# A change to a kernel

A Trainium2 kernel in raw Bass. Each change is traced through the code before it is run; then its result is given, and at the end why.

## The inputs

The reference program's inputs, by name, type and shape:

~~~text
L0_attn_x: float32 [8, 512, 512]
L0_attn_W: float32 [512, 512]
L0_attn_target_W: float32 [512, 512]
L0_attn_delta_W: float32 [512, 512]
L0_ffn_W_syn: float32 [2048, 512]
L0_ffn_b_syn: float32 [2048]
L0_ffn_W_out: float32 [512, 2048]
L0_ffn_b_out: float32 [512]
L0_ffn_gamma: float32 [512]
L0_ffn_beta: float32 [512]
~~~

## The kernel

This version passes the check below.

~~~python
import concourse.bass as bass
from concourse import mybir
from contextlib import ExitStack
FP32 = mybir.dt.float32
FP16 = mybir.dt.float16
I32 = mybir.dt.int32
ALU = mybir.AluOpType
ACT = mybir.ActivationFunctionType
AX = mybir.AxisListType.X
P = 128
TOK, D, N = 4096, 512, 2048
TILES = TOK // P
PAIRS = TILES // 2
KD = D // P
KN = N // P
QB = 4
HALF = N // 2
NZ = 256
BANK = 512
TOPK = max(1, int(N * (1.0 - 0.9)))
LN_EPS = 1e-5
H_LIMIT = 16384.0
X_SCALE = 512.0
U_SCALE = X_SCALE * X_SCALE
VAR_EPS = LN_EPS * X_SCALE * X_SCALE
SS_SCALE = 1.0 / D ** 3
ROUNDS = 5
SPREAD = 1.2945
MIDDLE = TOPK - 4.5
SIGN_MID = 2 * MIDDLE - N
SLOPE = 0.9 / (2 * N * 0.1755)
DAMP = 0.4
GATE = 8.5
LOWEST = -3.0e38
EARLY, BETWEEN = 30, 8
L_SEL, L_MM3, L_LN2, L_OUT = 2, 3, 4, 4
A_X, A_LN1, A_MM1 = 1, 3, 3
LAST = TILES - 1 + L_OUT
ZS, XS, OS = 6, 8, 3
TAIL = 4
def live(t):
    return 0 <= t < TILES
def upto(t):
    return min(max(t + 1, 0), TILES)
def postln_kernel(nc, x, xT, wT, dwT, w_synT, b_syn, w_outT, b_out, gamma, beta, out):
    ctx = ExitStack()
    with ctx:
        def sb(name, shape, dt=FP32):
            return ctx.enter_context(nc.sbuf_tensor(name, shape, dt))
        def pb(name, shape, dt=FP32):
            return ctx.enter_context(nc.psum_tensor(name, shape, dt))
        def sem(name):
            return ctx.enter_context(nc.semaphore(name))
        def wait(eng, s, value):
            if value > 0:
                eng.wait_ge(s, value)
        t_syn = sb("t_syn", [P, KD, N], FP16)
        t_out = sb("t_out", [P, KN, D], FP16)
        weff = sb("weff", [P, KD, D])
        bias_z = sb("bias_z", [P, N])
        vecs = sb("vecs", [P, 3, D])
        bout_s, gamma_s, beta_s = vecs[:, 0, :], vecs[:, 1, :], vecs[:, 2, :]
        ones = sb("ones", [P, P])
        place = sb("place", [P, 8])
        cst = sb("cst", [P, 4])
        xT_sb = sb("xT_sb", [P, 2, KD, 2 * P])
        x1s = sb("x1s", [P, XS, D])
        x1b = sb("x1b", [P, 2, D])
        x1g = sb("x1g", [P, 2, D])
        xh = sb("xh", [P, 2, 2, D], FP16)
        xhT = sb("xhT", [P, 2, 2 * KD, P], FP16)
        z_sb = sb("z_sb", [P, ZS, N])
        w_sb = sb("w_sb", [P, N])
        hh = sb("hh", [P, 2, 2, N], FP16)
        hT = sb("hT", [P, 2, 2, KN, P], FP16)
        junk = sb("junk", [P, 2, N], FP16)
        junk_ln = sb("junk_ln", [P, 3, D], FP16)
        y_sb = sb("y_sb", [P, 2, D])
        sums = sb("sums", [P, 2, 2])
        nmean = sb("nmean", [P, 2, 2])
        ss = sb("ss", [P, 2, 3])
        var = sb("var", [P, 2, 3])
        rs = sb("rs", [P, 2, 3])
        b3 = sb("b3", [P, 2])
        t_col = sb("t_col", [P, 2, ROUNDS])
        base = sb("base", [P, 2])
        slope = sb("slope", [P, 2, ROUNDS])
        dev = sb("dev", [P, 2, ROUNDS])
        signs = sb("signs", [P, 2, ROUNDS])
        tmp = sb("tmp", [P, 4])
        start = sb("start", [P, 5])
        m8 = sb("m8", [P, 2, 8])
        pick = sb("pick", [P, 2, 8])
        thr = sb("thr", [P, 2])
        hit = sb("hit", [P, 2])
        ok = sb("ok", [P, 2])
        flag = sb("flag", [1, 1], I32)
        psyn = sb("psyn", [P, KD + 1])
        nsyn = sb("nsyn", [P, 1])
        pout = sb("pout", [P, KD])
        wsum = sb("wsum", [P, KD])
        wmean = sb("wmean", [P, KD])
        part = sb("part", [P, 3])
        part_out = sb("part_out", [P, 1])
        sc = sb("sc", [P, 20])
        b_in = sb("b_in", [P, KN])
        b_sq = sb("b_sq", [P, KN])
        z_ps = pb("z_ps", [P, 2, HALF])
        u_ps = pb("u_ps", [P, BANK])
        o_ps = [pb(f"o_ps{k}", [P, BANK]) for k in range(OS)]
        neg_syn = hT[:, 0, 0, :, :].rearrange("p k t -> p (k t)")
        neg_out = hT[:, 1, 1, :, :].rearrange("p k t -> p (k t)")
        side = [hT[:, j, 1 - j, 8 * k:8 * (k + 1), :].rearrange("p k t -> p (k t)") for j in range(2) for k in range(2)]
        syn_in = [z_sb[:, k, :] for k in range(KD)]
        out_in = [hh[:, k, :, :].rearrange("p h n -> p (h n)").bitcast(FP32) for k in range(2)] + \
                 [z_sb[:, KD + k, :] for k in range(2)]
        dw_in = w_sb[:, :].rearrange("p (k n) -> p k n", k=KD)
        ident = y_sb[:, 0, 0:P]
        x_loaded = [sem(f"x_loaded{j}") for j in range(2)]
        weff_loaded = [sem(f"weff_loaded{h}") for h in range(2)]
        syn_loaded = [sem(f"syn_loaded{k}") for k in range(KD)]
        out_loaded = [sem(f"out_loaded{k}") for k in range(KD)]
        vec_loaded = sem("vec_loaded")
        bsyn_loaded = sem("bsyn_loaded")
        b_loaded = sem("b_loaded")
        stored = [sem(f"stored{j}") for j in range(2)]
        pool_setup = sem("pool_setup")
        consts_made = sem("consts_made")
        weff_made = sem("weff_made")
        vecs_made = sem("vecs_made")
        abs_summed = sem("abs_summed")
        nnz_summed = sem("nnz_summed")
        part_summed = sem("part_summed")
        sums_ready = sem("sums_ready")
        scaled = sem("scaled")
        over = sem("over")
        t_syn_made = sem("t_syn_made")
        t_out_made = sem("t_out_made")
        setup_step = sem("setup_step")
        b_norm2 = sem("b_norm2")
        b_norm = sem("b_norm")
        sigma_var = sem("sigma_var")
        sigma_step = sem("sigma_step")
        u_ready = sem("u_ready")
        sq_done = [sem(f"sq_done{k}") for k in range(3)]
        r_mean = sem("r_mean")
        v_mean = sem("v_mean")
        ln_var = sem("ln_var")
        rs_ready = sem("rs_ready")
        b3_ready = sem("b3_ready")
        x1_ready = sem("x1_ready")
        x_hi = sem("x_hi")
        x_lo = sem("x_lo")
        xT_done = [sem(f"xT_done{j}") for j in range(2)]
        z_ready = sem("z_ready")
        z_evac = sem("z_evac")
        counted = sem("counted")
        t_first = sem("t_first")
        base_made = sem("base_made")
        t_second = sem("t_second")
        update_step = sem("update_step")
        updated = [sem(f"updated{r}") for r in (2, 3)]
        masked = sem("masked")
        max8_done = sem("max8_done")
        thr_made = sem("thr_made")
        selected = sem("selected")
        flag_ready = sem("flag_ready")
        flag_read = sem("flag_read")
        h_made = sem("h_made")
        h_hi = sem("h_hi")
        h_lo = sem("h_lo")
        hiT = [[sem(f"hiT{j}{i}") for i in range(j + 1)] for j in range(2)]
        loT = [[sem(f"loT{j}{i}") for i in range(j + 1)] for j in range(2)]
        x1b_made = sem("x1b_made")
        x1g_made = sem("x1g_made")
        m3_done = sem("m3_done")
        r_made = sem("r_made")
        centred = sem("centred")
        v_made = sem("v_made")
        y_ready = sem("y_ready")
        def ln_no(s):
            return s + A_LN1 + 1
        def count_no(t, r):
            s = t + (r == ROUNDS - 1)
            whole = 4 * upto(s - 1) + upto(s - 2)
            order = [0] * live(s) + [4] * live(s - 1) + [1, 2, 3] * live(s)
            if s == 1:
                order = [0, 1, 4, 2, 3]
            return whole + order.index(r) + 1
        def parts(t):
            return [slice(0, HALF), slice(HALF, N)] if t == TILES - 1 else [slice(0, N)]
        def chunks(cut):
            return slice(cut.start // P, cut.stop // P)
        def flag_at(t):
            if t < OS:
                return o_ps[t][0:1, 0:1]
            return z_ps[0:1, 1, 0:1]
        block = ctx.enter_context(nc.Block())
        @block.sync
        def _(sp):
            xT_v = xT.rearrange("(k p) t -> p k t", p=P)
            out_v = out.rearrange("(t p) d -> p t d", p=P)
            syn_v = w_synT.rearrange("(k p) n -> p k n", p=P)
            outw_v = w_outT.rearrange("(k p) d -> p k d", p=P)
            def load(pair):
                j = pair % 2
                wait(sp, u_ready, 2 * pair - 2)
                sp.dma_start(xT_sb[:, j, :, :], xT_v[:, :, pair * 2 * P:(pair + 1) * 2 * P]).then_inc(x_loaded[j], 16)
            def load_out(k):
                dst = out_in[k].rearrange("p (c d) -> p c d", d=D)
                sp.dma_start(dst, outw_v[:, QB * k:QB * (k + 1), :]).then_inc(out_loaded[k], 16)
            wT_v, dwT_v = (a.rearrange("(k p) n -> p k n", p=P) for a in (wT, dwT))
            for h in range(2):
                sp.dma_start(weff[:, 2 * h:2 * h + 2, :], wT_v[:, 2 * h:2 * h + 2, :]).then_inc(weff_loaded[h], 16)
                sp.dma_start(dw_in[:, 2 * h:2 * h + 2, :], dwT_v[:, 2 * h:2 * h + 2, :]).then_inc(weff_loaded[h], 16)
            load(0)
            sp.dma_start(b_in[:, :], b_syn.rearrange("(p a) -> p a", p=P)).then_inc(b_loaded, 16)
            for k in range(KD):
                sp.dma_start(syn_in[k], syn_v[:, k, :]).then_inc(syn_loaded[k], 16)
            def transpose_x(t):
                j = t % 2
                sp.wait_ge(x_hi, t + 1)
                sp.wait_ge(x_lo, t + 1)
                wait(sp, z_ready, 2 * t - 2)
                sp.dma_start_transpose(out=xhT[:, j, :, :], in_=xh[:, j, :, :].rearrange("p h d -> p (h d)"))\
                    .then_inc(xT_done[j], 16)
            def transpose_hi(t):
                j = t % 2
                for i, cut in enumerate(parts(t)):
                    sp.wait_ge(h_hi, t + 1 + i)
                    wait(sp, m3_done, t - 1)
                    sp.dma_start_transpose(out=hT[:, j, 0, chunks(cut), :], in_=hh[:, j, 0, cut]).then_inc(hiT[j][i], 16)
            def transpose_lo(t):
                j = t % 2
                for i, cut in enumerate(parts(t)):
                    sp.wait_ge(h_lo, t + 1 + i)
                    wait(sp, m3_done, t - 1)
                    sp.dma_start_transpose(out=hT[:, j, 1, chunks(cut), :], in_=hh[:, j, 1, cut]).then_inc(loT[j][i], 16)
            def store(t):
                j = t % 2
                sp.wait_ge(y_ready, t + 1)
                sp.dma_start(out_v[:, t:t + 1, :], y_sb[:, j:j + 1, :]).then_inc(stored[j], 16)
            transpose_x(0)
            sp.dma_start(bias_z[:, :], b_syn.rearrange("(a n) -> a n", a=1).broadcast_to([P, N]))\
                .then_inc(bsyn_loaded, 16)
            load(1)
            load_out(0)
            load_out(1)
            load_out(2)
            transpose_x(1)
            load_out(3)
            for k, src in enumerate((b_out, gamma, beta)):
                sp.dma_start(vecs[:, k, :], src.rearrange("(a n) -> a n", a=1).broadcast_to([P, D])).then_inc(vec_loaded, 16)
            load(2)
            for s in range(1, LAST + 2):
                if s % 2 and (s + 5) // 2 < PAIRS:
                    load((s + 5) // 2)
                if live(s + A_X):
                    transpose_x(s + A_X)
                if live(s - L_SEL):
                    transpose_hi(s - L_SEL)
                    transpose_lo(s - L_SEL)
                if live(s - 1 - L_OUT):
                    store(s - 1 - L_OUT)
            for j in range(2):
                sp.wait_ge(stored[j], 16 * (TILES // 2))
        @block.gpsimd
        def _(pool):
            g = nc.gpsimd
            made = 0
            for ap, value in ((ident, 0.0), (ones[:, :], 1.0), (cst[:, 0:3], -0.5), (cst[:, 3:4], 0.5),
                              (sums[:, :, :], 0.0), (ss[:, :, :], 0.0), (nmean[:, :, :], 0.0)):
                g.memset(ap, value).then_inc(pool_setup, 1)
                made += 1
            for k in range(8):
                g.memset(place[:, k:k + 1], float(N - 2 * (TOPK - 1 - k))).then_inc(pool_setup, 1)
                made += 1
            pool.wait_ge(pool_setup, made)
            g.affine_select(out=ident, in_=ident, compare_op=ALU.not_equal, fill=1.0, base=0,
                            pattern=[[-1, P]], channel_multiplier=1).then_inc(consts_made, 1)
            pool.wait_ge(consts_made, 1)
            def bias_norm():
                pool.wait_ge(b_norm2, 1)
                g.tensor_tensor(sc[:, 3:4], sc[:, 16:17], cst[:, 3:4], ALU.pow).then_inc(b_norm, 1)
            def sigma():
                pool.wait_ge(sigma_var, 1)
                g.tensor_tensor(start[:, 0:1], sc[:, 14:15], cst[:, 3:4], ALU.pow).then_inc(sigma_step, 1)
                pool.wait_ge(sigma_step, 1)
                g.tensor_scalar(start[:, 1:2], start[:, 0:1], SPREAD, sc[:, 17:18], ALU.mult, ALU.add).then_inc(sigma_step, 1)
                g.tensor_scalar(start[:, 2:3], start[:, 0:1], -SLOPE, None, ALU.mult).then_inc(sigma_step, 1)
                pool.wait_ge(sigma_step, 3)
                g.tensor_scalar(start[:, 3:4], start[:, 2:3], SIGN_MID, start[:, 1:2], ALU.mult, ALU.add).then_inc(sigma_step, 1)
                g.tensor_scalar(start[:, 4:5], start[:, 2:3], SIGN_MID, None, ALU.mult).then_inc(sigma_step, 1)
                pool.wait_ge(sigma_step, 5)
            def mean_r(t):
                pool.wait_ge(r_made, t + 1)
                wait(pool, centred, t - 1)
                g.tensor_scalar(nmean[:, 0, t % 2:t % 2 + 1], sums[:, 0, t % 2:t % 2 + 1], -1.0 / D, None, ALU.mult)\
                    .then_inc(r_mean, 1)
            def mean_v(t):
                pool.wait_ge(v_made, t + 1)
                wait(pool, b3_ready, t - 1)
                g.tensor_scalar(nmean[:, 1, t % 2:t % 2 + 1], sums[:, 1, t % 2:t % 2 + 1], -1.0 / D, None, ALU.mult)\
                    .then_inc(v_mean, 1)
            def scales(s):
                j, a, l, e = s % 2, s + A_LN1, s - L_MM3, s - L_OUT
                wait(pool, sq_done[0], upto(a))
                wait(pool, sq_done[1], upto(l))
                wait(pool, sq_done[2], upto(e))
                g.tensor_scalar(var[:, j, :], ss[:, j, :], SS_SCALE, VAR_EPS, ALU.mult, ALU.add).then_inc(ln_var, 1)
                pool.wait_ge(ln_var, ln_no(s))
                g.tensor_tensor(rs[:, j, :], var[:, j, :], cst[:, 0:3], ALU.pow).then_inc(rs_ready, 1)
                if live(e):
                    pool.wait_ge(rs_ready, ln_no(s))
                    pool.wait_ge(v_mean, e + 1)
                    g.tensor_tensor(b3[:, j:j + 1], nmean[:, 1, e % 2:e % 2 + 1], rs[:, j, 2:3], ALU.mult).then_inc(b3_ready, 1)
            def add_bout(t):
                pool.wait_ge(x1_ready, t + 1)
                wait(pool, r_made, t - 1)
                g.tensor_tensor(x1b[:, t % 2, :], x1s[:, t % XS, :], bout_s, ALU.add).then_inc(x1b_made, 1)
            def add_beta(t):
                wait(pool, v_made, t - 1)
                g.tensor_tensor(x1g[:, t % 2, :], x1s[:, t % XS, :], beta_s, ALU.add).then_inc(x1g_made, 1)
            steps_made = [0]
            def step(ins):
                steps_made[0] += 1
                ins.then_inc(update_step, 1)
                return steps_made[0]
            def second_base(t):
                pool.wait_ge(t_first, t + 1)
                g.tensor_tensor(base[:, t % 2:t % 2 + 1], t_col[:, t % 2, 1:2], start[:, 4:5], ALU.add).then_inc(base_made, 1)
            def update(t, r):
                j = t % 2
                signed, new, old = signs[:, j, r:r + 1], dev[:, j, r:r + 1], dev[:, j, r - 1:r]
                before = slope[:, j, r - 1:r] if r > 2 else start[:, 2:3]
                q = [tmp[:, k:k + 1] for k in range(4)]
                if r == 2:
                    pool.wait_ge(counted, count_no(t, 1))
                    made_old = step(g.tensor_scalar(old, signs[:, j, r - 1:r], SIGN_MID, None, ALU.add))
                    pool.wait_ge(update_step, made_old)
                pool.wait_ge(counted, count_no(t, r))
                crossed = step(g.tensor_scalar(q[0], signed, SIGN_MID, old, ALU.add, ALU.mult))
                made_dev = step(g.tensor_scalar(new, signed, SIGN_MID, None, ALU.add))
                pool.wait_ge(update_step, crossed)
                damp = step(g.tensor_scalar(q[1], q[0], 0.0, -DAMP, ALU.is_lt, ALU.mult))
                move = new
                if r == ROUNDS - 2:
                    pool.wait_ge(update_step, made_dev)
                    squared = step(g.tensor_scalar(q[2], new, new, None, ALU.mult))
                pool.wait_ge(update_step, damp)
                damped = step(g.tensor_scalar(slope[:, j, r:r + 1], q[1], before, before, ALU.mult, ALU.add))
                if r == ROUNDS - 2:
                    pool.wait_ge(update_step, squared)
                    move = q[3]
                    far = step(g.tensor_scalar(move, q[2], GATE ** 2, new, ALU.is_gt, ALU.mult))
                    pool.wait_ge(update_step, far)
                    wait(pool, selected, t - 1)
                else:
                    pool.wait_ge(t_second, t + 1)
                    pool.wait_ge(update_step, damped)
                g.tensor_scalar(t_col[:, j, r + 1:r + 2], move, slope[:, j, r:r + 1], t_col[:, j, r:r + 1],
                                ALU.mult, ALU.add).then_inc(updated[r - 2], 1)
                pool.wait_ge(updated[r - 2], t + 1)
            scales(-3)
            scales(-2)
            bias_norm()
            sigma()
            scales(-1)
            for s in range(LAST + 1):
                l, e = s - L_MM3, s - L_OUT
                if s > TILES and live(l):
                    add_beta(l)
                if live(l):
                    mean_r(l)
                if live(s):
                    second_base(s)
                if live(l + 1):
                    if l + 1 == 0:
                        pool.wait_ge(vecs_made, 1)
                    add_bout(l + 1)
                if live(s + A_LN1) or live(l) or live(e):
                    scales(s)
                if s <= TILES and live(l):
                    add_beta(l)
                if live(s):
                    update(s, 2)
                if live(l):
                    mean_v(l)
                if live(s):
                    update(s, 3)
        @block.scalar
        def _(act):
            a_ = nc.scalar
            def sum_syn(k, i, n):
                act.wait_ge(syn_loaded[k], 16)
                wait(act, abs_summed, i - 1)
                a_.activation(junk[:, i % 2, 0:n], syn_in[k][:, 0:n], ACT.Abs, accum_out=psyn[:, k:k + 1]).then_inc(abs_summed, 1)
            def sign_syn(i):
                c, k = divmod(i, KD)
                act.wait_ge(scaled, 1)
                wait(act, t_syn_made, i - 3)
                a_.activation(side[i % 4], syn_in[k][:, c * HALF:(c + 1) * HALF], ACT.Sign, bias=sc[:, 2:3])\
                    .then_inc(over, 1)
            def sum_out(k):
                act.wait_ge(out_loaded[k], 16)
                act.wait_ge(nnz_summed, 1)
                act.wait_ge(abs_summed, 2 + k)
                a_.activation(junk[:, k % 2, :], out_in[k], ACT.Abs, accum_out=pout[:, k:k + 1]).then_inc(abs_summed, 1)
            def sum_nnz():
                act.wait_ge(t_syn_made, KD)
                act.wait_ge(abs_summed, 2)
                a_.activation(junk[:, 0, 0:KD * NZ].rearrange("p (k n) -> p k n", k=KD), t_syn[:, :, 0:NZ], ACT.Square,
                              accum_out=nsyn[:, :]).then_inc(nnz_summed, 1)
            def square1(s, t):
                act.wait_ge(u_ready, t + 1)
                wait(act, ln_var, ln_no(s - 2))
                wait(act, sq_done[0], t)
                a_.activation(junk_ln[:, 0, :], u_ps[:, :], ACT.Square, scale=D / X_SCALE,
                              accum_out=ss[:, s % 2, 0:1]).then_inc(sq_done[0], 1)
            def square2(s, t):
                act.wait_ge(r_made, t + 1)
                wait(act, ln_var, ln_no(s - 2))
                wait(act, sq_done[1], t)
                a_.activation(junk_ln[:, 1, :], o_ps[t % OS][:, :], ACT.Square, bias=sums[:, 0, t % 2:t % 2 + 1], scale=-float(D),
                              accum_out=ss[:, s % 2, 1:2]).then_inc(sq_done[1], 1)
            def square3(s, t):
                act.wait_ge(v_made, t + 1)
                wait(act, ln_var, ln_no(s - 2))
                wait(act, sq_done[2], t)
                a_.activation(junk_ln[:, 2, :], o_ps[t % OS][:, :], ACT.Square, bias=sums[:, 1, t % 2:t % 2 + 1], scale=-float(D),
                              accum_out=ss[:, s % 2, 2:3]).then_inc(sq_done[2], 1)
            def count(t, r):
                j = t % 2
                if r == 0:
                    act.wait_ge(z_evac, 2 * t + 2)
                    act.wait_ge(sigma_step, 5)
                    act.wait_ge(nnz_summed, 1)
                    act.wait_ge(abs_summed, 4)
                    at = start[:, 1:2]
                else:
                    at = t_col[:, j, r:r + 1]
                    if r == 1:
                        act.wait_ge(t_first, t + 1)
                    elif r == 2:
                        act.wait_ge(t_second, t + 1)
                    else:
                        act.wait_ge(updated[r - 3], t + 1)
                    if r == ROUNDS - 1:
                        wait(act, selected, t - 1)
                n = count_no(t, r)
                wait(act, counted, n - 2)
                a_.activation(junk[:, n % 2, :], z_sb[:, t % ZS, :], ACT.Sign, bias=at, scale=-1.0,
                              accum_out=signs[:, j, r:r + 1]).then_inc(counted, 1)
            def first_step(t):
                act.wait_ge(counted, count_no(t, 0))
                a_.activation(t_col[:, t % 2, 1:2], signs[:, t % 2, 0:1], ACT.Identity,
                              bias=start[:, 3:4], scale=start[:, 2:3]).then_inc(t_first, 1)
            def second_step(t):
                act.wait_ge(counted, count_no(t, 1))
                act.wait_ge(base_made, t + 1)
                a_.activation(t_col[:, t % 2, 2:3], signs[:, t % 2, 1:2], ACT.Identity,
                              bias=base[:, t % 2:t % 2 + 1], scale=start[:, 2:3]).then_inc(t_second, 1)
            def ln1_out(s, t):
                act.wait_ge(rs_ready, ln_no(s))
                wait(act, x1g_made, t - XS + 1)
                a_.activation(x1s[:, t % XS, :], u_ps[:, :], ACT.Copy, scale=rs[:, s % 2, 0:1]).then_inc(x1_ready, 1)
            def hi_x(t):
                act.wait_ge(x1_ready, t + 1)
                wait(act, xT_done[t % 2], 16 * (t // 2))
                a_.activation(xh[:, t % 2, 0, :], x1s[:, t % XS, :], ACT.Copy).then_inc(x_hi, 1)
            def ln3_out(s, t):
                act.wait_ge(b3_ready, t + 1)
                wait(act, stored[t % 2], 16 * (t // 2))
                a_.activation(y_sb[:, t % 2, :], o_ps[t % OS][:, :], ACT.Identity, bias=b3[:, s % 2:s % 2 + 1],
                              scale=rs[:, s % 2, 2:3]).then_inc(y_ready, 1)
            def hi_h(t):
                wait(act, h_lo, t - 1)
                wait(act, hiT[t % 2][0], 16 * (t // 2))
                for i, cut in enumerate(parts(t)):
                    act.wait_ge(h_made, t + 1 + i)
                    a_.activation(hh[:, t % 2, 0, cut], z_sb[:, t % ZS, cut], ACT.Copy, scale=sc[:, 6:7]).then_inc(h_hi, 1)
            square1(-3, 0)
            ln1_out(-3, 0)
            hi_x(0)
            sum_syn(2, 0, N)
            sum_syn(3, 1, HALF)
            square1(-2, 1)
            sign_syn(0)
            sign_syn(1)
            sign_syn(2)
            ln1_out(-2, 1)
            hi_x(1)
            sign_syn(3)
            sign_syn(4)
            sum_nnz()
            for i in range(5, 8):
                sign_syn(i)
            sum_out(0)
            square1(-1, 2)
            sum_out(1)
            count(0, 0)
            first_step(0)
            ln1_out(-1, 2)
            hi_x(2)
            count(0, 1)
            second_step(0)
            square1(0, 3)
            count(0, 2)
            ln1_out(0, 3)
            count(0, 3)
            hi_x(3)
            for s in range(1, LAST + 1):
                l, e, a = s - L_MM3, s - L_OUT, s + A_LN1
                if live(s):
                    count(s, 0)
                if live(s):
                    first_step(s)
                if live(a):
                    square1(s, a)
                if s == TILES:
                    count(s - 1, 4)
                if live(l):
                    square2(s, l)
                if live(s - 1) and 1 < s < TILES:
                    count(s - 1, 4)
                if live(s):
                    count(s, 1)
                    second_step(s)
                if s == 1:
                    count(0, 4)
                if live(s):
                    count(s, 2)
                if live(a):
                    ln1_out(s, a)
                if live(s - 1):
                    hi_h(s - 1)
                if live(s):
                    count(s, 3)
                if live(a):
                    hi_x(a)
                if live(e):
                    ln3_out(s, e)
                if live(l):
                    square3(s + 1, l)
        @block.vector
        def _(dve):
            v = nc.vector
            nstep = [0]
            def link(ins):
                nstep[0] += 1
                ins.then_inc(setup_step, 1)
                dve.wait_ge(setup_step, nstep[0])
            def syn_weights(i):
                c, k = divmod(i, KD)
                below_lo = neg_syn[:, (i % 2) * HALF:(i % 2 + 1) * HALF]
                wait(dve, t_syn_made, i - 1)
                link(v.tensor_scalar(below_lo, syn_in[k][:, c * HALF:(c + 1) * HALF], sc[:, 2:3], -1.0, ALU.is_lt, ALU.mult))
                dve.wait_ge(over, i + 1)
                v.tensor_tensor(t_syn[:, k, c * HALF:(c + 1) * HALF], side[i % 4], below_lo, ALU.max).then_inc(t_syn_made, 1)
            def first_weights(h):
                ks = range(2 * h, 2 * h + 2)
                dve.wait_ge(weff_loaded[h], 32)
                for k in ks:
                    v.scalar_tensor_tensor(weff[:, k, :], weff[:, k, :], 1.0, dw_in[:, k, :], ALU.mult, ALU.add,
                                           accum_out=wsum[:, k:k + 1]).then_inc(setup_step, 1)
                nstep[0] += 2
                dve.wait_ge(setup_step, nstep[0])
                dve.wait_ge(consts_made, 1)
                for k in ks:
                    at = weff[:, k, k * P:(k + 1) * P]
                    v.tensor_tensor(at, at, ident, ALU.add).then_inc(setup_step, 1)
                nstep[0] += 2
                link(v.tensor_scalar(wmean[:, 2 * h:2 * h + 2], wsum[:, 2 * h:2 * h + 2], 1.0, -U_SCALE / D, ALU.add, ALU.mult))
                for k in ks:
                    v.tensor_scalar(weff[:, k, :], weff[:, k, :], U_SCALE, wmean[:, k:k + 1], ALU.mult, ALU.add)\
                        .then_inc(weff_made, 1)
            def sum_syn(k, n0, i):
                dve.wait_ge(syn_loaded[k], 16)
                src = syn_in[k][:, n0:N]
                link(v.scalar_tensor_tensor(w_sb[:, n0:N], src, -1.0, src, ALU.mult, ALU.max, accum_out=psyn[:, i:i + 1]))
            def first_sums():
                dve.wait_ge(b_loaded, 16)
                v.tensor_reduce(part[:, 1:2], b_in[:, :], AX, ALU.add).then_inc(setup_step, 1)
                nstep[0] += 1
                link(v.tensor_tensor(b_sq[:, :], b_in[:, :], b_in[:, :], ALU.mult))
                link(v.tensor_reduce(part[:, 2:3], b_sq[:, :], AX, ALU.add))
            def syn_scale():
                dve.wait_ge(abs_summed, 2)
                v.tensor_reduce(part[:, 0:1], psyn[:, :], AX, ALU.add).then_inc(part_summed, 1)
                dve.wait_ge(sums_ready, 1)
                link(v.tensor_scalar(sc[:, 0:1], o_ps[0][:, 0:1], 1.0 / (N * D), None, ALU.mult))
                link(v.tensor_scalar(sc[:, 1:2], sc[:, 0:1], 1e-8, 0.5, ALU.add, ALU.mult))
                v.tensor_scalar(sc[:, 2:3], sc[:, 1:2], -1.0, None, ALU.mult).then_inc(scaled, 1)
                dve.wait_ge(scaled, 1)
                v.tensor_copy(sc[:, 16:17], o_ps[0][:, 2:3]).then_inc(b_norm2, 1)
                link(v.tensor_scalar(sc[:, 17:18], o_ps[0][:, 1:2], 1.0 / N, None, ALU.mult))
            def scaling():
                dve.wait_ge(b_norm, 1)
                link(v.scalar_tensor_tensor(sc[:, 4:5], sc[:, 0:1], float(D), sc[:, 3:4], ALU.mult, ALU.add))
                link(v.tensor_scalar(sc[:, 4:5], sc[:, 4:5], 1e-20, None, ALU.max))
                link(v.tensor_scalar(sc[:, 5:6].bitcast(I32), sc[:, 4:5].bitcast(I32), 0x7F800000, None,
                                     ALU.bitwise_and))
                link(v.reciprocal(sc[:, 6:7], sc[:, 5:6]))
                link(v.tensor_scalar(sc[:, 6:7], sc[:, 6:7], H_LIMIT, None, ALU.mult))
            def spread():
                v.tensor_scalar(sc[:, 7:8], sc[:, 0:1], 1.0 / X_SCALE, None, ALU.mult).then_inc(setup_step, 1)
                v.tensor_scalar(sc[:, 12:13], sc[:, 16:17], 1.0 / N, None, ALU.mult).then_inc(setup_step, 1)
                v.tensor_scalar(sc[:, 13:14], sc[:, 17:18], sc[:, 17:18], None, ALU.mult).then_inc(setup_step, 1)
                v.tensor_scalar(sc[:, 15:16], sc[:, 0:1], sc[:, 0:1], 1.0 / NZ, ALU.mult, ALU.mult).then_inc(setup_step, 1)
                nstep[0] += 4
                dve.wait_ge(setup_step, nstep[0])
                link(v.tensor_tensor(sc[:, 12:13], sc[:, 12:13], sc[:, 13:14], ALU.subtract))
                link(v.tensor_scalar(sc[:, 12:13], sc[:, 12:13], 0.0, None, ALU.max))
            def spread_out():
                dve.wait_ge(sums_ready, 2)
                v.scalar_tensor_tensor(sc[:, 14:15], o_ps[1][:, 0:1], sc[:, 15:16], sc[:, 12:13], ALU.mult, ALU.add)\
                    .then_inc(sigma_var, 1)
            def sum_out(k):
                dve.wait_ge(out_loaded[k], 16)
                link(v.scalar_tensor_tensor(w_sb[:, :], out_in[k], -1.0, out_in[k], ALU.mult, ALU.max,
                                            accum_out=pout[:, k:k + 1]))
            def out_part():
                dve.wait_ge(abs_summed, 4)
                v.tensor_reduce(part_out[:, :], pout[:, :], AX, ALU.add).then_inc(part_summed, 1)
            def out_scale():
                dve.wait_ge(sums_ready, 3)
                link(v.tensor_scalar(sc[:, 8:9], o_ps[2][:, 0:1], 1.0 / (N * D), None, ALU.mult))
                link(v.tensor_scalar(sc[:, 9:10], sc[:, 8:9], 1e-8, 0.5, ALU.add, ALU.mult))
                link(v.tensor_scalar(sc[:, 10:11], sc[:, 9:10], -1.0, None, ALU.mult))
                link(v.tensor_scalar(sc[:, 11:12], sc[:, 5:6], sc[:, 8:9], X_SCALE / H_LIMIT, ALU.mult, ALU.mult))
            def out_weights(k):
                wait(dve, t_out_made, k)
                link(v.tensor_scalar(neg_out, out_in[k], sc[:, 10:11], None, ALU.is_lt))
                v.scalar_tensor_tensor(t_out[:, QB * k:QB * (k + 1), :].rearrange("p c d -> p (c d)"), out_in[k],
                                       sc[:, 9:10], neg_out, ALU.is_gt, ALU.subtract).then_inc(t_out_made, 1)
            def scale_vecs():
                dve.wait_ge(vec_loaded, 48)
                v.tensor_scalar(vecs[:, :, :], vecs[:, :, :], X_SCALE, None, ALU.mult).then_inc(vecs_made, 1)
            def lo_h(t):
                j = t % 2
                wait(dve, loT[j][0], 16 * (t // 2))
                for i, cut in enumerate(parts(t)):
                    dve.wait_ge(h_hi, t + 1 + i)
                    v.scalar_tensor_tensor(hh[:, j, 1, cut], z_sb[:, t % ZS, cut], sc[:, 6:7], hh[:, j, 0, cut], ALU.mult,
                                           ALU.subtract).then_inc(h_lo, 1)
            def below(t):
                dve.wait_ge(updated[-1], t + 1)
                wait(dve, max8_done, t)
                z = z_sb[:, t % ZS, :]
                v.scalar_tensor_tensor(w_sb[:, :], z, t_col[:, t % 2, ROUNDS - 1:ROUNDS], z, ALU.is_le, ALU.mult)\
                    .then_inc(masked, 1)
            def top8(t):
                dve.wait_ge(masked, t + 1)
                v.max(out=m8[:, t % 2, :], in_=w_sb[:, :]).then_inc(max8_done, 1)
            def select(t):
                j = t % 2
                said = signs[:, j, ROUNDS - 1:ROUNDS]
                dve.wait_ge(max8_done, t + 1)
                dve.wait_ge(counted, count_no(t, 4))
                v.tensor_scalar(pick[:, j, :], place[:, :], said, None, ALU.is_equal, ALU.add,
                                accum_out=hit[:, j:j + 1]).then_inc(thr_made, 1)
                dve.wait_ge(thr_made, 2 * t + 1)
                v.scalar_tensor_tensor(ok[:, j:j + 1], m8[:, j, 0:1], t_col[:, j, ROUNDS - 1:ROUNDS], hit[:, j:j + 1],
                                       ALU.is_lt, ALU.mult).then_inc(selected, 1)
                v.scalar_tensor_tensor(pick[:, j, :], place[:, :], said, m8[:, j, :],
                                       ALU.is_equal, ALU.mult, accum_out=thr[:, j:j + 1]).then_inc(thr_made, 1)
            def evac(t, c):
                dve.wait_ge(z_ready, 2 * t + c + 1)
                if t == 0:
                    dve.wait_ge(bsyn_loaded, 16)
                if c == 0:
                    wait(dve, h_lo, t - ZS + 1)
                if t == KD:
                    dve.wait_ge(t_out_made, KD)
                v.scalar_tensor_tensor(z_sb[:, t % ZS, c * HALF:(c + 1) * HALF], z_ps[:, c, :], sc[:, 7:8],
                                       bias_z[:, c * HALF:(c + 1) * HALF], ALU.mult, ALU.add).then_inc(z_evac, 1)
            def lo_x(t):
                j = t % 2
                dve.wait_ge(x_hi, t + 1)
                wait(dve, xT_done[j], 16 * (t // 2))
                v.tensor_tensor(xh[:, j, 1, :], x1s[:, t % XS, :], xh[:, j, 0, :], ALU.subtract).then_inc(x_lo, 1)
            def general(t):
                j = t % 2
                dve.wait_ge(flag_ready, t + 1)
                v.tensor_copy(flag[:, :], flag_at(t)).then_inc(flag_read, 1)
                dve.wait_ge(flag_read, t + 1)
                good = dve.value_load(flag[0:1, 0:1], min_val=0, max_val=P)
                with dve.If(good != P):
                    v.tensor_copy(w_sb[:, :], z_sb[:, t % ZS, :])
                    dve.drain()
                    full, last = divmod(TOPK - 1, 8)
                    with dve.Fori(0, full):
                        v.max(out=m8[:, j, :], in_=w_sb[:, :])
                        dve.drain()
                        v.match_replace(out=w_sb[:, :], in_to_replace=m8[:, j, :], in_values=w_sb[:, :],
                                        imm_value=LOWEST)
                        dve.drain()
                    v.max(out=m8[:, j, :], in_=w_sb[:, :])
                    dve.drain()
                    v.tensor_scalar(thr[:, j:j + 1], m8[:, j, last:last + 1], 0.0, None, ALU.max)
                    dve.drain()
            def hidden(t):
                dve.wait_ge(thr_made, 2 * t + 2)
                for cut in parts(t):
                    z = z_sb[:, t % ZS, cut]
                    v.scalar_tensor_tensor(z, z, thr[:, t % 2:t % 2 + 1], z, ALU.is_ge, ALU.mult).then_inc(h_made, 1)
            def centre(t):
                dve.wait_ge(r_mean, t + 1)
                dve.wait_ge(sq_done[1], t + 1)
                if t == 0:
                    dve.wait_ge(vecs_made, 1)
                v.scalar_tensor_tensor(o_ps[t % OS][:, :], o_ps[t % OS][:, :], nmean[:, 0, t % 2:t % 2 + 1], gamma_s,
                                       ALU.add, ALU.mult).then_inc(centred, 1)
            def add_v(s, t):
                dve.wait_ge(centred, t + 1)
                dve.wait_ge(rs_ready, ln_no(s - 1))
                dve.wait_ge(x1g_made, t + 1)
                wait(dve, v_mean, t - 1)
                wait(dve, sq_done[2], t - 1)
                v.scalar_tensor_tensor(o_ps[t % OS][:, :], o_ps[t % OS][:, :], rs[:, (s - 1) % 2, 1:2], x1g[:, t % 2, :],
                                       ALU.mult, ALU.add, accum_out=sums[:, 1, t % 2:t % 2 + 1]).then_inc(v_made, 1)
            def add_r(t):
                dve.wait_ge(m3_done, t + 1)
                dve.wait_ge(x1b_made, t + 1)
                wait(dve, r_mean, t - 1)
                wait(dve, sq_done[1], t - 1)
                v.scalar_tensor_tensor(o_ps[t % OS][:, :], o_ps[t % OS][:, :], sc[:, 11:12], x1b[:, t % 2, :],
                                       ALU.mult, ALU.add, accum_out=sums[:, 0, t % 2:t % 2 + 1]).then_inc(r_made, 1)
            first_weights(0)
            first_weights(1)
            first_sums()
            sum_syn(0, 0, 0)
            lo_x(0)
            sum_syn(1, 0, 1)
            sum_syn(3, HALF, KD)
            syn_scale()
            for i in range(3):
                syn_weights(i)
            spread()
            syn_weights(3)
            lo_x(1)
            for i in range(4, 7):
                syn_weights(i)
            spread_out()
            evac(0, 0)
            syn_weights(7)
            evac(0, 1)
            scaling()
            sum_out(2)
            evac(1, 0)
            sum_out(3)
            out_part()
            lo_x(2)
            evac(1, 1)
            out_scale()
            out_weights(0)
            below(0)
            top8(0)
            out_weights(1)
            select(0)
            lo_x(3)
            evac(2, 0)
            general(0)
            hidden(0)
            scale_vecs()
            evac(2, 1)
            out_weights(2)
            lo_h(0)
            out_weights(3)
            for s in range(3, LAST + 1):
                f, l, d, a = s - L_SEL, s - L_MM3, s - L_LN2, s + A_X
                if s == 3:
                    evac(s, 0)
                if live(f):
                    below(f)
                    top8(f)
                if live(a):
                    lo_x(a)
                if live(f):
                    select(f)
                if live(d):
                    centre(d)
                if live(f):
                    general(f)
                    hidden(f)
                if live(d):
                    add_v(s, d)
                if live(s) and s > 3:
                    evac(s, 0)
                if live(f):
                    lo_h(f)
                if live(s):
                    evac(s, 1)
                if live(l):
                    add_r(l)
        @block.tensor
        def _(pe):
            mm = nc.tensor.matmul
            def mm1(t):
                j = (t // 2) % 2
                pe.wait_ge(x_loaded[j], 16 * (t // 4 + 1))
                wait(pe, x1_ready, t)
                for k in range(KD):
                    if t == 0:
                        pe.wait_ge(weff_made, k + 1)
                    last = mm(u_ps[:, :], xT_sb[:, j, k, (t % 2) * P:(t % 2 + 1) * P], weff[:, k, :],
                              start=k == 0, stop=k == KD - 1)
                last.then_inc(u_ready, 1)
            def mm2(t, c):
                j = t % 2
                if c == 0:
                    pe.wait_ge(xT_done[j], 16 * (t // 2 + 1))
                if c == 1 and OS <= t - L_SEL:
                    pe.wait_ge(flag_read, t - L_SEL + 1)
                wait(pe, z_evac, 2 * t + c - 1)
                for k in range(KD):
                    if t == 0:
                        pe.wait_ge(t_syn_made, c * KD + k + 1)
                    for h in range(2):
                        for b in range(HALF // BANK):
                            n0 = c * HALF + b * BANK
                            last = mm(z_ps[:, c, b * BANK:(b + 1) * BANK], xhT[:, j, h * KD + k, :],
                                      t_syn[:, k, n0:n0 + BANK], start=k == 0 and h == 0,
                                      stop=k == KD - 1 and h == 1)
                last.then_inc(z_ready, 1)
            def mm3_hi(t):
                j = t % 2
                wait(pe, y_ready, t - OS + 1)
                if t < OS:
                    pe.wait_ge(flag_read, t + 1)
                for i, cut in enumerate(parts(t)):
                    pe.wait_ge(hiT[j][i], 16 if i else 16 * (t // 2 + 1))
                    for c in range(cut.start // P, cut.stop // P):
                        mm(o_ps[t % OS][:, :], hT[:, j, 0, c, :], t_out[:, c, :], start=c == 0, stop=False)
            def mm3_lo(t):
                j = t % 2
                for i, cut in enumerate(parts(t)):
                    pe.wait_ge(loT[j][i], 16 if i else 16 * (t // 2 + 1))
                    for c in range(cut.start // P, cut.stop // P):
                        last = mm(o_ps[t % OS][:, :], hT[:, j, 1, c, :], t_out[:, c, :], start=False, stop=c == KN - 1)
                last.then_inc(m3_done, 1)
            def flags(t):
                pe.wait_ge(selected, t + 1)
                wait(pe, flag_read, t)
                if t >= OS:
                    pe.wait_ge(z_evac, 2 * upto(t + 1))
                mm(flag_at(t), ones[:, 0:1], ok[:, t % 2:t % 2 + 1], start=True, stop=True).then_inc(flag_ready, 1)
            def total(dst, src, made, count):
                pe.wait_ge(made, count)
                mm(dst, ones[:, :], src, start=True, stop=True).then_inc(sums_ready, 1)
            def keep_busy(n):
                for _ in range(n):
                    mm(z_ps[:, 1, BANK:BANK + P], ones[:, :], ones[:, :], start=True, stop=True)
            pe.wait_ge(consts_made, 1)
            keep_busy(EARLY)
            mm1(0)
            keep_busy(BETWEEN)
            mm1(1)
            keep_busy(BETWEEN)
            total(o_ps[0][:, 0:3], part[:, :], part_summed, 1)
            keep_busy(BETWEEN)
            mm2(0, 0)
            total(o_ps[1][:, 0:1], nsyn[:, :], nnz_summed, 1)
            mm1(2)
            mm2(0, 1)
            mm2(1, 0)
            mm1(3)
            mm2(1, 1)
            total(o_ps[2][:, 0:1], part_out[:, :], part_summed, 2)
            mm1(4)
            for s in range(2, LAST + 1):
                f, l = s - L_SEL, s - L_MM3
                if live(s):
                    mm2(s, 0)
                if live(s) and not OS <= f:
                    mm2(s, 1)
                if live(l):
                    if l == 0:
                        pe.wait_ge(t_out_made, KD)
                    mm3_hi(l)
                if live(f):
                    flags(f)
                if live(l):
                    mm3_lo(l)
                if live(s) and OS <= f:
                    mm2(s, 1)
                if live(s + A_MM1):
                    mm1(s + A_MM1)
_INS = ["x", "xT", "wT", "dwT", "w_synT", "b_syn", "w_outT", "b_out", "gamma", "beta"]
def kernel(L0_attn_x, L0_attn_W, L0_attn_target_W, L0_attn_delta_W, L0_ffn_W_syn, L0_ffn_b_syn, L0_ffn_W_out,
           L0_ffn_b_out, L0_ffn_gamma, L0_ffn_beta):
    import numpy as np
    import concourse.bacc as bacc
    from concourse.bass_utils import run_bass_kernel_spmd
    x = np.asarray(L0_attn_x)
    shape = x.shape
    x = x.reshape(TOK, D)
    host = {"x": x, "xT": x.T, "wT": np.asarray(L0_attn_W).T, "dwT": np.asarray(L0_attn_delta_W).T,
            "w_synT": np.asarray(L0_ffn_W_syn).T, "b_syn": np.asarray(L0_ffn_b_syn),
            "w_outT": np.asarray(L0_ffn_W_out).T, "b_out": np.asarray(L0_ffn_b_out),
            "gamma": np.asarray(L0_ffn_gamma), "beta": np.asarray(L0_ffn_beta)}
    nc = bacc.Bacc("TRN2", target_bir_lowering=False, num_devices=1)
    arrays, args = {}, []
    for name in _INS:
        a = np.ascontiguousarray(host[name])
        arrays[f"in_{name}"] = a
        args.append(nc.dram_tensor(f"in_{name}", a.shape, mybir.dt.from_np(a.dtype), kind="ExternalInput").ap())
    args.append(nc.dram_tensor("out_y", (TOK, D), FP32, kind="ExternalOutput").ap())
    postln_kernel(nc, *args)
    r = run_bass_kernel_spmd(nc, [arrays], core_ids=[0])
    return r.results[0]["out_y"].reshape(shape)
~~~

## The check

Each version is built for the chip and then run in the instruction-level simulator with its race detector on. The run must end, and the outputs must be finite and agree with the reference within bounds. A version can fail by a data race, a semaphore race, a deadlock, NaN or inf, wrong values, a read of memory that it has not written, or a refusal by the build. The simulator fills memory that was never written with NaN and refuses most reads of bytes that still belong to an earlier tile.

## Change 1, to the kernel above

~~~diff
--- before.py
+++ after.py
@@ -167,6 +167,7 @@
         flag_ready = sem("flag_ready")
         flag_read = sem("flag_read")
         h_made = sem("h_made")
+        h_checked = sem("h_checked")
         h_hi = sem("h_hi")
         h_lo = sem("h_lo")
         hiT = [[sem(f"hiT{j}{i}") for i in range(j + 1)] for j in range(2)]
@@ -226,6 +227,7 @@
                     .then_inc(xT_done[j], 16)
             def transpose_hi(t):
                 j = t % 2
+                sp.wait_ge(h_checked, t + 1)
                 for i, cut in enumerate(parts(t)):
                     sp.wait_ge(h_hi, t + 1 + i)
                     wait(sp, m3_done, t - 1)
@@ -478,7 +480,7 @@
                 wait(act, hiT[t % 2][0], 16 * (t // 2))
                 for i, cut in enumerate(parts(t)):
                     act.wait_ge(h_made, t + 1 + i)
-                    a_.activation(hh[:, t % 2, 0, cut], z_sb[:, t % ZS, cut], ACT.Copy, scale=sc[:, 6:7]).then_inc(h_hi, 1)
+                    a_.activation(hh[:, t % 2, 0, cut], w_sb[:, cut], ACT.Copy, scale=sc[:, 6:7]).then_inc(h_hi, 1)
             square1(-3, 0)
             ln1_out(-3, 0)
             hi_x(0)
@@ -641,11 +643,12 @@
                 wait(dve, loT[j][0], 16 * (t // 2))
                 for i, cut in enumerate(parts(t)):
                     dve.wait_ge(h_hi, t + 1 + i)
-                    v.scalar_tensor_tensor(hh[:, j, 1, cut], z_sb[:, t % ZS, cut], sc[:, 6:7], hh[:, j, 0, cut], ALU.mult,
+                    v.scalar_tensor_tensor(hh[:, j, 1, cut], w_sb[:, cut], sc[:, 6:7], hh[:, j, 0, cut], ALU.mult,
                                            ALU.subtract).then_inc(h_lo, 1)
             def below(t):
                 dve.wait_ge(updated[-1], t + 1)
                 wait(dve, max8_done, t)
+                wait(dve, h_lo, t)
                 z = z_sb[:, t % ZS, :]
                 v.scalar_tensor_tensor(w_sb[:, :], z, t_col[:, t % 2, ROUNDS - 1:ROUNDS], z, ALU.is_le, ALU.mult)\
                     .then_inc(masked, 1)
@@ -669,7 +672,7 @@
                 if t == 0:
                     dve.wait_ge(bsyn_loaded, 16)
                 if c == 0:
-                    wait(dve, h_lo, t - ZS + 1)
+                    wait(dve, h_made, t - ZS + 1)
                 if t == KD:
                     dve.wait_ge(t_out_made, KD)
                 v.scalar_tensor_tensor(z_sb[:, t % ZS, c * HALF:(c + 1) * HALF], z_ps[:, c, :], sc[:, 7:8],
@@ -679,14 +682,22 @@
                 dve.wait_ge(x_hi, t + 1)
                 wait(dve, xT_done[j], 16 * (t // 2))
                 v.tensor_tensor(xh[:, j, 1, :], x1s[:, t % XS, :], xh[:, j, 0, :], ALU.subtract).then_inc(x_lo, 1)
+            def hidden(t):
+                dve.wait_ge(thr_made, 2 * t + 2)
+                for cut in parts(t):
+                    z = z_sb[:, t % ZS, cut]
+                    v.scalar_tensor_tensor(w_sb[:, cut], z, thr[:, t % 2:t % 2 + 1], z, ALU.is_ge, ALU.mult).then_inc(h_made, 1)
             def general(t):
                 j = t % 2
+                z = z_sb[:, t % ZS, :]
                 dve.wait_ge(flag_ready, t + 1)
                 v.tensor_copy(flag[:, :], flag_at(t)).then_inc(flag_read, 1)
                 dve.wait_ge(flag_read, t + 1)
                 good = dve.value_load(flag[0:1, 0:1], min_val=0, max_val=P)
                 with dve.If(good != P):
-                    v.tensor_copy(w_sb[:, :], z_sb[:, t % ZS, :])
+                    dve.wait_ge(h_hi, t + len(parts(t)))
+                    dve.drain()
+                    v.tensor_copy(w_sb[:, :], z)
                     dve.drain()
                     full, last = divmod(TOPK - 1, 8)
                     with dve.Fori(0, full):
@@ -699,11 +710,11 @@
                     dve.drain()
                     v.tensor_scalar(thr[:, j:j + 1], m8[:, j, last:last + 1], 0.0, None, ALU.max)
                     dve.drain()
-            def hidden(t):
-                dve.wait_ge(thr_made, 2 * t + 2)
-                for cut in parts(t):
-                    z = z_sb[:, t % ZS, cut]
-                    v.scalar_tensor_tensor(z, z, thr[:, t % 2:t % 2 + 1], z, ALU.is_ge, ALU.mult).then_inc(h_made, 1)
+                    v.scalar_tensor_tensor(w_sb[:, :], z, thr[:, j:j + 1], z, ALU.is_ge, ALU.mult)
+                    dve.drain()
+                    v.tensor_scalar(hh[:, j, 0, :], w_sb[:, :], sc[:, 6:7], None, ALU.mult)
+                    dve.drain()
+                dve.sem_inc(h_checked, 1)
             def centre(t):
                 dve.wait_ge(r_mean, t + 1)
                 dve.wait_ge(sq_done[1], t + 1)
@@ -760,8 +771,8 @@
             select(0)
             lo_x(3)
             evac(2, 0)
+            hidden(0)
             general(0)
-            hidden(0)
             scale_vecs()
             evac(2, 1)
             out_weights(2)
@@ -781,8 +792,8 @@
                 if live(d):
                     centre(d)
                 if live(f):
+                    hidden(f)
                     general(f)
-                    hidden(f)
                 if live(d):
                     add_v(s, d)
                 if live(s) and s > 3:
~~~

### Trace

1. The hunks in order.
 - New semaphore `h_checked`.
 - `transpose_hi` gains `sp.wait_ge(h_checked, t + 1)`.
 - `hi_h` (ACT) reads `w_sb[:, cut]` instead of `z_sb[:, t % ZS, cut]`.
 - `lo_h` (DVE) makes the same move.
 - `below` gains `wait(dve, h_lo, t)`.
 - `evac` with c == 0 waits on `h_made` at t-ZS+1 instead of `h_lo`.
 - `hidden` writes `w_sb[:, cut]`, leaving z intact.
 - `general` gains a wait on `h_hi` and a drain, rebuilds `w_sb` and `hh[:, j, 0, :]` inside the If, and ends with `dve.sem_inc(h_checked, 1)` outside it.
 - `hidden` now precedes `general`, in the setup and in the loop.

2. Who writes `w_sb` before its first read under the new use? `hidden(t)` covers the whole row: one cut 0:2048 for t below 31, and 0:1024 with 1024:2048 for t = 31. `hi_h(t)` runs `act.wait_ge(h_made, t + 1 + i)`. At t = 0 the value is 1. At t = 31 the values are 32 and 33, and `h_made` reaches 31 + 2 = 33, its second half arriving at 33. Each ACT read therefore follows its own DVE write.

3. Does `hidden(t)` overwrite `w_sb` while `top8(t)` still reads the masked copy? `select(t)` waits `max8_done` at t+1 and later increments `thr_made`. `hidden` waits `thr_made` at 2t+2, for example 2 at t = 0 and 64 at t = 31. The max has completed by then, and `masked` was met before it. The write-after-read is closed.

4. Does `below(t+1)` overwrite `w_sb` while ACT reads tile t? `below(t)` now has `wait(dve, h_lo, t)`. For t = 1 this asks 1, so `lo_h(0)` has completed, and `lo_h(0)` began only after `h_hi` reached 1. Both readers of tile 0 are done. For t = 31 it asks 31, which is tile 30's single increment. Tile 31's second increment comes later and cannot fill an earlier count. `below(0)` follows `sum_out(3)`, whose `link` waits for completion. Between `hidden(t)` and `lo_h(t)` the DVE list holds `general`, `add_v` and `evac`, or in the setup `scale_vecs`, `evac(2, 1)` and `out_weights(2)`. Only the If body of `general` touches `w_sb`.

5. Is the weaker wait in `evac` enough for the z slot? At t = 6 slot 0 is reused and `h_made >= 1` is asked. Readers of tile 0's z are the five counts, `below`, `hidden`, and the If body. The last count is covered because `select(0)` waits `counted` at `count_no(0, 4)` before `hidden(0)`. Earlier counts are ordered through the threshold chain. `hidden(0)` completes at `h_made` 1. The If body drains before the DVE goes on to any `evac`. `hi_h` and `lo_h` no longer read z. At t = 31 the wait is 26, with tile 25 in slot 1, the same slot as 31. Nothing later expects z to have been thresholded in place, since both readers moved.

6. The conditional path: may its writes collide with ACT or with a transpose? Inside the If, `dve.wait_ge(h_hi, t + len(parts(t)))` asks t+1 for ordinary tiles, and 33 for t = 31, the full count. So `hi_h(t)` has finished reading `w_sb` and writing `hh[:, j, 0, :]`. The drain then settles the DVE's own `hidden`, which read `thr`. Each later dependent step has a drain: copy, max and match_replace, `thr`, rebuilt `w_sb`, rebuilt `hh`. The old transpose of slot j was cleared by `wait(act, hiT[t % 2][0], 16 * (t // 2))` in `hi_h(t)`, which the `h_hi` wait carries over. The new transpose of tile t is held by `h_checked`.

7. Is the sequencer increment a sound completion signal? The Trainium skill's PSUM page warns that an increment on a nop can fire while engine work is in flight, and names drain as the point where the engine is idle. On the taken path the last line before the increment is `dve.drain()` after the `hh` write. On the untaken path the DVE wrote nothing that `transpose_hi` reads; ACT's write is covered by `sp.wait_ge(h_hi, t + 1 + i)`. One increment per tile gives 32 in total, and the largest wait is 32. A single writer in order leaves no ambiguous wait.

8. Can the early `hidden` or the wait inside the If deadlock? DVE step t+2 runs `hidden(t)` then `general(t)`. `hi_h(t)` sits in ACT step t+1, behind `count(t+1, 0..2)`, `square1(t+4)`, `square2(t-2)`, `count(t, 4)` and `ln1_out(t+4)`. The counts need `evac(t+1, *)`, in DVE step t+1 (or setup). `square2(t-2)` needs `add_r(t-2)`, also step t+1. Pool's `add_beta(t-2)` asks `v_made` t-3, step t at the latest. None needs anything after `general(t)`.

9. The other arm is `flag_ready`. `flags(t)` in PE step t+2 follows `mm3_hi(t-1)`, which needs `transpose_hi(t-1)`, which needs `h_checked` at t, from `general(t-1)` in DVE step t+1. For tile 0, `flags(0)` has no mm3 before it. Every edge points to an earlier tile. SP, blocked at `transpose_hi(t)`, delays `transpose_x(t+4)`; `general(t)` does not need that, since SP step t+2 has issued `transpose_x(t+3)`. `hi_h(t)` waits `hiT` only of tile t-2.

10. Does an early `hi_h(0)` overrun weights still being read from `hh`? `out_in[0]` and `out_in[1]` alias `hh`. `out_weights(1)` waits `t_out_made` 1, so tile 0's bytes in `hh[:, 0]` are free before `hidden(0)` is issued. `lo_h(0)` comes after too. Tile 1's `hh[:, 1]` is written after `below(1)` in the loop; `out_weights(2)` has waited `t_out_made` 2. Closed.

11. Values and legality. The provisional row is finite: it is z times 0 or 1, scaled by the same `sc[:, 6:7]`, with a threshold that is a finite sum of selected maxima. A tile whose flag fails is rebuilt with the repaired threshold before its transpose, and `lo_h(t)` follows `general(t)`, so both halves use the same `w_sb`. The new operands are SBUF tiles on ACT and DVE with matching shapes. No buffer is added.

12. Forecast: every moved access finds an ordering line. The riskiest is the DVE rewrite of `hh[:, j, 0, :]` against ACT and the transpose, closed by `dve.wait_ge(h_hi, t + len(parts(t)))`, the final drain, and `sp.wait_ge(h_checked, t + 1)`. What remains is the acceptance of the standalone increment by the builder and detector, against which no printed line speaks. The version is expected to pass.

Verdict before the run: it passes the check (chance of passing: 86 in 100).

### Result

The version passed the check. It also gave the right result on a Trainium2 chip.

## Why change 1 passed

A near version failed with a data race:

~~~text
RaceCondition: Single-core race (core 0)
WRITE(w_sb) without proper synchronization with prior op READ(w_sb) which is DVE instruction #98, but this WRITE is only synchronized with DVE instructions through #97.
Prior Instruction I-4066 : DVE TensorScalarPtr wait:S[h_hi]>=2 out=[dt.float16@hh_set+6144:[[8192, 128], [1, 2048]]] in=[dt.float32@w_sb_set:[[2048, 128], [1, 2048]], dt.float32@sc_set+6:[[20, 128], [1, 1]], dt.float16@hh_set+4096:[[8192, 128], [1, 2048]]] op0=AluOpType.mult reverse0=False op1=AluOpType.subtract reverse1=False apply_transpose=False is_tensor_scalar_addr=False is_scalar_tensor_tensor=True is_tensor_tensor_scan=False negate_second_output=False  update:S[h_lo]++1
[cut]
~~~

From that version to this one:

~~~diff
--- before.py
+++ after.py
@@ -649,4 +649,5 @@
                 dve.wait_ge(updated[-1], t + 1)
                 wait(dve, max8_done, t)
+                wait(dve, h_lo, t)
                 z = z_sb[:, t % ZS, :]
                 v.scalar_tensor_tensor(w_sb[:, :], z, t_col[:, t % 2, ROUNDS - 1:ROUNDS], z, ALU.is_le, ALU.mult)\
~~~

The riskiest new access is `below(t)` overwriting `w_sb`. `lo_h` now reads `w_sb[:, cut]`, so the previous tile's last read on DVE lies after `top8` and `hidden`. `wait(dve, max8_done, t)` shows only that the previous `top8` is done. `wait(dve, h_lo, t)` covers `lo_h(t-1)`, and that op itself waited for ACT's `h_hi`, so both readers are finished.

The near version lacked that one line. Its message names the prior read: `S[h_hi]>=2`, output at offset 6144 = 4096 + 2048, which is `hh[:, 1, 1, :]`, so `lo_h(1)`. The write to `w_sb` is likely `below(2)`, the next write after it. It was synchronized only through DVE instruction #97, one short of #98. With the line, `below(2)` asks `h_lo` 2. The rule comes from the message: a compute instruction's write needs synchronization with an earlier compute instruction's read, even one on the same engine, here the DVE.

Before the change `lo_h` read `z_sb`, so `top8` was the last `w_sb` reader on the ordinary path and `max8_done` sufficed. Tile 0 was covered anyway: `out_weights(3)` follows `lo_h(0)`, and its `link` waits on a later DVE op. The near version on a chip: not run.

The trace in hindsight. Step 4 decided it: it traced the `h_lo` counts, 1 for t = 1 and 31 for t = 31, to the finished readers. Step 9 has one false sentence, "Every edge points to an earlier tile". `flags(t)` waits `selected` at t + 1, which is tile t, and for t from 3 to 30 `z_evac` at 2 * (t + 2), which includes tile t + 1; at t = 3 that is 10. There is still no cycle, because `select(t)` and `evac(t+1, 1)` both precede `general(t)` in DVE order. The result settles step 12's doubt whether build and detector accept `dve.sem_inc(h_checked, 1)`. Whether the If body executed is not shown.

To carry over. When a later read on the same engine is moved into a scratch buffer that each tile reuses, check that the next overwrite waits for that new last reader, not only for the old one.
